# A change to a kernel

A Trainium2 kernel in raw Bass. Each change is traced through the code before it is run; then its result is given, and at the end why.

## The inputs

From the reference program:

~~~python
kernel_name = 'mk_xattn_ffn_d1_seqx_r4_b2c291'
~~~

The reference program's inputs, by name, type and shape:

~~~text
x: float32 [32, 128, 256]
ctx_1024: float32 [32, 128, 256]
itok_BxS_8_8191: int32 [32, 128]
itok_BxS2_1_8191: int32 [32, 128]
mask_BxSxS2_if1: int32 [32, 128, 128]
L0_xattn_W_q: float32 [256, 256]
L0_xattn_W_k: float32 [256, 256]
L0_xattn_W_v: float32 [256, 256]
L0_xattn_W_o: float32 [256, 256]
L0_ffn_W_exp: float32 [256, 1024]
L0_ffn_b_exp: float32 [1024]
L0_ffn_up_weights: float32 [10, 512, 2, 2]
L0_ffn_up_bias: float32 [1024]
L0_ffn_down_weights: float32 [10, 512, 2, 2]
L0_ffn_W_con: float32 [1024, 256]
L0_ffn_b_con: float32 [256]
L0_ffn_down_bias: float32 [256]
~~~

## The kernel

This version passes the check below. Parts that the changes do not touch are left out, as marked.

~~~python
from collections import namedtuple
from functools import partial
from contextlib import ExitStack
import concourse.bass as bass
from concourse import mybir
ALU = mybir.AluOpType
ACT = mybir.ActivationFunctionType
AX_X = mybir.AxisListType.X
F32 = mybir.dt.float32
F32R = mybir.dt.float32r
BF16 = mybir.dt.bfloat16
I32 = mybir.dt.int32
P = 128
BATCHES = 32
DM = 256
KD = DM // P
HEADS, HD = 16, 16
HID = 1024
HC = HID // P
GB = 4
G = BATCHES // GB
GT = GB * P
BLOCK_STAGES = 7
MIX_STAGES = 3
PARTS = 3
# ... lines 26 to 35 left out
FACTOR_AT = [HC * (2 ** (k + 1) - 2) for k in range(BLOCK_STAGES)]
FACTOR_N = HC * (2 ** (BLOCK_STAGES + 1) - 2)
MIX_UP = [(k, blk * 2 * s + sub, blk * 2 * s + sub + s, blk * s + sub)
          for k, s in enumerate((1, 2, 4)) for blk in range(HC // (2 * s)) for sub in range(s)]
MIX_DOWN = [x for k in (2, 1, 0) for x in MIX_UP if x[0] == k]
def build(nc, x, ctx_t, masks, pos, slopes, w_attn, w_exp_t, w_con, up_bias, out_bias,
          up_factors, down_factors, up_mix, down_mix, ones, out):
    part_scr = nc.dram_tensor("part_scr", (2, 2, PARTS, DM, GT), BF16).ap()
    pos_scr = nc.dram_tensor("pos_scr", (2, PARTS, P, GT), BF16).ap()
    max_scr = nc.dram_tensor("max_scr", (GB, PARTS * HEADS, P), BF16).ap()
    with ExitStack() as stack:
        def sb(name, shape, dt=F32):
            return stack.enter_context(nc.sbuf_tensor(name, shape, dt))
        def sem(name):
            return stack.enter_context(nc.semaphore(name))
        def region(name, *lives):
            tensors, size = [], 0
            for n, life in enumerate(lives):
                words = 0
                with ExitStack() as at_start:
                    for m, (shape, dt) in enumerate(life):
                        tensors.append(at_start.enter_context(nc.sbuf_tensor(f"{name}_{n}_{m}", [P, *shape], dt)))
                        count = 1
                        for d in shape:
                            count *= d
                        words += count // 2 if dt == BF16 else count
                size = max(size, words)
            sb(name, [P, size])
            return tensors
        ident = sb("ident", [P, P])
        ident_bf = sb("ident_bf", [P, P], BF16)
        x_all = sb("x_all", [P, BATCHES, DM])
        hid_bias = sb("hid_bias", [P, HC])
        upb = sb("upb", [P, HC])
        bias_sum = sb("bias_sum", [P, DM])
        mixw = [sb(f"mixw{d}", [P, MIX_STAGES, HC // 2, 4]) for d in range(2)]
# ... lines 72 to 76 left out
        row_least = sb("row_least", [P, 1])
        row_masked = sb("row_masked", [P, 1])
        masked = sb("masked", [P, GB], I32)
        mask_squares = x_all[:, BATCHES // 2:, :].rearrange("p b n -> p (b n)")
        all_masks = mask_squares.bitcast(I32)
        w_oh = sb("w_oh", [P, KD, DM], F32R)
        w_ol = sb("w_ol", [P, KD, DM], F32R)
# ... lines 84 to 89 left out
        ah = sb("ah", [P, KD, GT], F32R)
# ... lines 91 to 93 left out
        recip = sb("recip", [P, 2, HEADS])
        attn = sb("attn", [P, GB, DM])
        values_1 = sb("values1", [P, GB, HEADS, VW])
        mix_tmp = sb("mix_tmp", [P, MIX_TMP, DM + 1])
# ... lines 98 to 107 stand in the diff
        stack_ = ((HEADS, GT), BF16)
        (q_stack_0, k_stack_0, values_0, w2h, w2l, gh, gl) = region(
            "attend_mem", [stack_, stack_, ((GB, HEADS, VW), F32)],
            [*[((HC, DM), F32R)] * 2, *[((HID_BUFS, GT), F32R)] * 2])
        (q_stack_1, k_stack_1, wa, posi, posf, posr, posp, slope, outb, gf, x_res, y_out) = region(
            "odd_stack_mem", [stack_, stack_],
            [((4, KD, DM), F32), ((2, GT), I32), ((2, GT), F32), ((2, GT), F32), ((2, PARTS, GT), BF16), ((2,), F32),
             ((2, DM), F32)],
            [((HID_BUFS, GT), F32), *[((GB, DM), F32)] * 2])
# ... lines 117 to 119 left out
        psum = stack.enter_context(nc.psum_tensor("psum", [P, 8, 512], F32))
        wa_in = [sem(f"wa_in{w}") for w in range(4)]
        pos_in = sem("pos_in")
        all_masks_in, squares_done, least_found, rows_found, masked_full, masked_ready = (
            sem(n) for n in ("all_masks_in", "squares_done", "least_found", "rows_found", "masked_full", "masked_ready"))
# ... lines 125 to 137 left out
        pos_val, pos_hi, pos_rest, pos_mid, pos_split = (sem(f"pos_{n}") for n in ("val", "hi", "rest", "mid", "split"))
        pos_stored = sem("pos_stored")
# ... lines 140 to 153 left out
        pair_full = [sem(f"pair_full{c}") for c in range(2)]
        pair_free = [sem(f"pair_free{c}") for c in range(2)]
        turn_full = sem("turn_full")
        turn_free = sem("turn_free")
        pv_full = sem("pv_full")
        pv_free = sem("pv_free")
# ... lines 160 to 167 stand in the diff
            sem(n) for n in ("m_over", "m_zero", "m_safe", "m_hi", "m_rest", "m_mid", "m_split"))
        max_stored = [sem(f"max_stored{b}") for b in range(GB)]
        max_in = [sem(f"max_in{b}") for b in range(GB)]
        den_done = sem("den_done")
# ... lines 172 to 183 left out
        FIRST_STEP, LOOP_STEP, LOOP_TURNS, LAST_STEP = -2, 1, 2, G
        BUTTERFLIES = {G - 2: "down mixes", G - 1: "up mixes", G: "products"}
        def stages(step):
            return [g if 0 <= g < G else None for g in (step, step - 1, step + 2, step + 1)]
        SCORE_T = [("exp", 1, 2 * GB), ("max", 0, 0), ("turn_x", 2, 1), ("query", 2, 1)]
        SCORE = [("max", 0, 2 * GB), ("value", 3, 1), ("output", 1, 1)]
        PAIR = [("key", 3, 1), ("attn", 1, 1)]
# ... lines 191 to 200 left out
        pair_table = counts(PAIR)
# ... lines 202 to 208 left out
        def at(table, name, g):
            value = table[name, g.start]
            if isinstance(g.turn, int) and g.turn == 0 and isinstance(g.n, int):
                return value
            by = table[name, g.start + 2] - value
            return value + by * g.turn
# ... lines 215 to 219 left out
        def wait(eng, s, value):
            if not (isinstance(value, int) and value <= 0):
                eng.wait_ge(s, value)
        def wait_apart(eng, s, value):
            if isinstance(value, int):
                wait(eng, s, value)
            else:
                eng.wait_ge(s, value)
                eng.sem_inc(waits_passed, 1)
# ... lines 229 to 233 left out
        def pipeline(eng, step, begin=0):
            for j in range(begin, LOOP_STEP):
                step(None, *groups(j))
            with eng.Fori(0, LOOP_TURNS) as turn:
# ... lines 238 to 241 left out
        def norm_stats(g, batches):
            xg = x_all[:, bass.ds(GB * g, GB), :]
            for b in batches:
                last = nc.vector.bn_stats(stats[:, b, :], xg[:, b, :])
                if b == GB - 1:
                    last.then_inc(stats_done, 1)
# ... lines 248 to 252 left out
        def norm_apply(dve, g, n, batches=range(GB)):
            xg = x_all[:, bass.ds(GB * g, GB), :]
            if batches[0] == 0:
                dve.wait_ge(rstd_done, n + 1)
            for b in batches:
                last = nc.vector.tensor_scalar(xn[:, b, :], xg[:, b, :], mean_var[:, b, 0:1], rstd[:, b:b + 1],
                                               ALU.subtract, ALU.mult)
                if b == GB - 1:
                    last.then_inc(xn_done, 1)
        def norm_rstd(pool, n):
            wait_apart(pool, var_done, n + 1)
            nc.gpsimd.tensor_scalar(var_eps[:, :], mean_var[:, :, 1], EPS, None, ALU.add).then_inc(eps_done, 1)
            wait_apart(pool, eps_done, n + 1)
            nc.gpsimd.tensor_tensor(rstd[:, :], var_eps[:, :], neg_half[:, :], ALU.pow).then_inc(rstd_done, 1)
        def mixes():
            for d, (bufs, plan) in ((1, ([mix_spare[:, :, 0:DM], down_a], MIX_DOWN)), (0, ([mix_spare, wet], MIX_UP))):
# ... lines 269 to 271 left out
                    wa0, wb0, wa1, wb1 = (0, 1, 2, 3) if d == 0 else (0, 2, 1, 3)
                    yield src, dst, a, b, a, w[:, wa0:wa0 + 1], w[:, wb0:wb0 + 1]
                    yield src, dst, a, b, b, w[:, wa1:wa1 + 1], w[:, wb1:wb1 + 1]
        all_mixes = list(enumerate(mixes()))
# ... lines 276 to 283 stand in the diff
        def mix_source_ready(eng, n):
# ... lines 285 to 291 stand in the diff
                eng.wait_ge(mix_out, n)
        last_block = (BLOCK_STAGES - 1) % 2
        SLOT = [psum[:, 0:2, :], psum[:, 2:4, :]]
        PV, TURN = psum[:, 4, :], psum[:, 5, :]
        PAIR_BANK = [psum[:, 6, :], psum[:, 7, :]]
# ... lines 297 to 300 left out
        made_pieces += [tuple(w[:, c:c + HC // 2, :].rearrange(flat) for w in (w2h, w2l)) for c in (0, HC // 2)]
        def use(s, name, g):
            return at(slot_table[s], name, g)
        def max_use(g, i):
            return (i % 2, use(i % 2, "max", g) + i // 2) if g.start == 0 else (1, use(1, "max", g) + i)
        def bank_is_full(eng, s, name, g, c):
            if c == 0:
                eng.wait_ge(half_full[s], at(half_table[s], name, g) + 1)
            else:
                eng.wait_ge(slot_full[s], use(s, name, g) + 1)
        def round_of(g):
            return g.start // 2 + g.turn
        with nc.Block() as block:
            @block.sync
            def _(sp):
# ... lines 316 to 318 left out
                def load_ctx(g):
                    sp.dma_start(ctx_raw[:], ctx_t[bass.ds(g, 1)].rearrange("g p k n -> p (g k) n"))\
                        .then_inc(ctx_in, 16)
                def store_parts(g, pieces):
                    for n in pieces:
# ... lines 324 to 330 stand in the diff
                def load_max(g, b):
                    wait_apart(sp, max_stored[b], 16 * (g.n + 1))
                    sp.dma_start(q_stack[g.start % 2][SCORE_ROWS:SCORE_ROWS_M, :, b * P:(b + 1) * P],
                                 max_scr[b].rearrange("(a h) n -> a h n", a=PARTS)).then_inc(max_in[b], 16)
                def load_stacks(g, attend, half):
                    r = g.start % 2
                    if half == 0:
                        if g.start == 0:
                            sp.wait_ge(pos_stored, 32)
# ... lines 340 to 346 stand in the diff
                    for side, st, pieces in ((0, q_stack[r], [(0, 0, 3), (3, 0, 2), (5, 0, 1)]),
                                             (1, k_stack[r], [(0, 0, 3), (3, 1, 2), (5, 2, 1)])):
                        scr = part_scr[r, side].rearrange("a (i h) n -> (a i) h n", h=HEADS)
                        for row, part, n in pieces:
                            if side == 0 or n == 1:
                                src = scr[HD * part:HD * (part + n), :, tok]
                            else:
                                src = scr[None, HD * part:HD * (part + 1), :, tok].to_broadcast([n, HD, HEADS, GT // 2])
                            sp.dma_start(st[HD * row:HD * (row + n), :, tok], src).then_inc(stack_in[r][half], 16)
                        row = 6 * HD + (PARTS if side == 0 else 0)
# ... lines 357 to 366 stand in the diff
                        if maxima and store is not None:
                            store_max(maxima, store)
                        if maxima and load is not None:
                            load_max(maxima, load)
                    if project and project.start + 1 < G:
                        load_x(project.n + 1, (project.start + 1) % 2)
                    if value:
                        store_parts(value, (2, 3))
# ... lines 375 to 381 stand in the diff
                    if value:
                        load_stacks(value, attend, 0)
                    with_max(load=0)
# ... lines 385 to 396 left out
                    if g and g.start + 1 < G:
                        for half in range(2):
                            wait_apart(sp, ctx_split[half], g.n + 1)
                        load_ctx(g.n + 1)
# ... lines 401 to 406 stand in the diff
                            wait_apart(sp, stack_in[r][half], 16 * STACK_DMAS * round_of(g))
                        store_parts(g, (0, 1))
                    if butterfly == "down mixes":
                        sp.wait_ge(grow, BLOCK_STAGES - 1)
                        sp.dma_start(factors[:], down_factors).then_inc(factors_in, 16)
# ... lines 412 to 422 left out
                sp.dma_start(all_masks.rearrange("p (g b n) -> p g (b n)", g=G, n=P),
# ... lines 424 to 430 left out
                for r in range(2):
                    for half in range(2):
                        sp.wait_ge(stack_in[r][half], 16 * STACK_DMAS * G // 2)
                for b in range(GB):
                    sp.wait_ge(max_in[b], 16 * G)
            @block.gpsimd
            def _(pool):
# ... lines 438 to 444 left out
                def third_parts(g, pieces):
                    for n in pieces:
                        wait_apart(pool, part2_done, 4 * g.n + n + 1)
                        nc.gpsimd.tensor_tensor(parts[:, n, 2], rest[:, n % 2], parts[:, n, 1], ALU.subtract)\
                            .then_inc(parts_done, 1)
                def split_max(g, b):
# ... lines 451 to 461 left out
                    nc.gpsimd.tensor_tensor(t[:, 3], t[:, 2], m_parts[:, b, 0], ALU.subtract).then_inc(m_rest, 1)
                    wait_apart(pool, m_rest, n)
                    nc.gpsimd.tensor_copy(m_parts[:, b, 1], t[:, 3]).then_inc(m_mid, 1)
                    wait_apart(pool, m_mid, n)
                    nc.gpsimd.tensor_tensor(m_parts[:, b, 2], t[:, 3], m_parts[:, b, 1], ALU.subtract)\
                        .then_inc(m_split, 1)
                def step(butterfly, maxima, attend, project, value):
                    for b in range(GB):
                        if maxima:
                            split_max(maxima, b)
                        if value and b == 0:
                            third_parts(value, (2, 3))
                        if project and b == 1:
                            norm_rstd(pool, project.n)
                    if butterfly == "products":
                        norm_rstd(pool, G)
                    if project and project.start == 0:
                        for r in range(2):
                            nc.gpsimd.memset(values[r][:], 1.0).then_inc(ones_ready, 1)
                    if project:
                        wait_apart(pool, ctx_high, 2 * project.n + 1)
                        nc.gpsimd.tensor_tensor(cl[:, 0], ctx_raw[:, 0], ch[:, 0].bitcast(F32), ALU.subtract)\
                            .then_inc(ctx_split[0], 1)
# ... lines 485 to 488 left out
            def _(act):
# ... lines 490 to 495 left out
                def take_rows(g, b):
                    act.wait_ge(turn_full, turn_at("rows", g, b) + 1)
                    nc.scalar.activation(max_rows[:, b, :], TURN.bitcast(BF16)[0:PARTS * HEADS, 0:P],
                                         ACT.Copy).then_inc(turn_free, 1)
                def take_values(g, c):
                    bank_is_full(act, 1, "value", g, c)
                    out_ = nc.scalar.activation(values[g.start % 2][:, 2 * c:2 * c + 2, :, 0:HD],
                                                SLOT[1][:, c, :].rearrange("p (b h d) -> p b h d", b=2, h=HEADS),
                                                ACT.Copy)
# ... lines 505 to 510 stand in the diff
                        act.wait_ge(pair_full[n - 2], at(pair_table, "key", g) + 1)
                    src = SLOT[0][:, n, :] if n < 2 else PAIR_BANK[n - 2]
                    nc.scalar.activation(parts[:, n, 0], src, ACT.Copy,
                                         scale=HD ** -0.5 if n < 2 else 1.0).then_inc(part1_done, 1)
                def second_part(g, n):
                    s, count = ((rest_done, g.n), (slot_free[0], use(0, "query", g)),
                                *((pair_free[m], at(pair_table, "key", g)) for m in range(2)))[n]
                    act.wait_ge(s, count + 1)
                    nc.scalar.activation(parts[:, n, 1], rest[:, n % 2], ACT.Copy).then_inc(part2_done, 1)
                def take_blocks(n):
                    if n == 0:
                        act.wait_ge(mix_out, N_MIX)
                    act.wait_ge(pre_full, n + 1)
                    nc.scalar.activation(mix_spare[:, 2 * n:2 * n + 2, :], SLOT[0][:, :, 0:DM + 1], ACT.Copy)\
                        .then_inc(pre_free, 1)
                def take_product(n):
                    act.wait_ge(made_full, n + 1)
                    nc.scalar.activation(made_pieces[n][0], SLOT[1].rearrange("p a n -> p (a n)"), ACT.Copy)\
                        .then_inc(made_high, 1)
                for w in range(4):
                    act.wait_ge(wa_in[w], 16)
                    nc.scalar.activation(w_high_part[w][:], wa[:, w], ACT.Copy).then_inc(w_high, 1)
                def step(butterfly, maxima, attend, project, value):
                    if project and project.start == 1:
                        act.wait_ge(all_masks_in, 16)
                        nc.scalar.activation(mask_squares, all_masks, ACT.Square).then_inc(squares_done, 1)
                    for i in range(2 * GB):
# ... lines 538 to 545 left out
                        if maxima and i in (4, 6):
                            take_rows(maxima, i // 2 - 2)
                        for n, (src, dst, a, b, o, wfirst, wsecond) in mix_turn(butterfly, i):
# ... lines 549 to 551 left out
                            nc.scalar.activation(mix_tmp[:, n % MIX_TMP, 0:src.shape[2]], src[:, a, :], ACT.Copy,
                                                 scale=wfirst).then_inc(mix_first, 1)
                        if butterfly == "products" and i in (2, 4):
# ... lines 555 to 559 left out
                    if butterfly == "up mixes":
                        take_product(0)
                    if maxima:
                        take_rows(maxima, 2)
                    if project:
                        for c in range(2):
                            bank_is_full(act, 0, "turn_x", project, c)
                            nc.scalar.activation(xh[:, c, :], SLOT[0][:, c, :], ACT.Copy).then_inc(x_high, 1)
                    if butterfly == "down mixes":
                        take_blocks(0)
                    if butterfly == "up mixes":
                        take_product(1)
                    if butterfly == "products":
                        take_product(4)
                    if value:
# ... lines 575 to 593 stand in the diff
                        second_part(project, 1)
                opening(step)
                pipeline(act, step)
            @block.vector
            def _(dve):
                turned = TURN.rearrange("p (h v) -> p h v", v=VW)
                def reduce_max(g, i):
# ... lines 601 to 603 left out
                    nc.vector.tensor_reduce(neg_max[:, b, s * HH:(s + 1) * HH],
                                            SLOT[slot].rearrange("p a (h n) -> p (a h) n", n=P),
                                            AX_X, ALU.max, negate=True).then_inc(slot_free[slot], 1)
# ... lines 607 to 609 left out
                def normalise(g, b):
# ... lines 611 to 617 left out
                    nc.vector.tensor_tensor(attn[:, b].rearrange("p (h d) -> p h d", d=HD), turned[:, :, 0:HD],
                                            recip[:, b % 2][:, :, None].to_broadcast([P, HEADS, HD]),
                                            ALU.mult).then_inc(turn_free, 1)
                def make_rest(g, n):
                    dve.wait_ge(part1_done, 4 * g.n + n + 1)
                    wait(dve, parts_done, 4 * g.n + n - 1)
                    src = SLOT[0][:, n, :] if n < 2 else PAIR_BANK[n - 2]
                    nc.vector.scalar_tensor_tensor(rest[:, n % 2], src, HD ** -0.5 if n < 2 else 1.0,
                                                   parts[:, n, 0], ALU.mult, ALU.subtract)\
                        .then_inc((rest_done, slot_free[0], *pair_free)[n], 1)
                def grow_blocks(d, k):
                    done = d * (BLOCK_STAGES - 1) + k - 1
                    if k == 1:
                        dve.wait_ge(factors_in, 16 * (d + 1))
                        if d == 1:
                            dve.wait_ge(pre_full, HC // 2)
                        prev = factors[:, 0:FACTOR_AT[1]].rearrange("p (c j) -> p c j", c=HC)
                    else:
                        dve.wait_ge(grow, done)
                        prev = blocks[(k - 1) % 2].rearrange("p c j -> p (c j)")[:, 0:HC * 2 ** k]\
                            .rearrange("p (c j) -> p c j", c=HC)
                    n = 2 ** k
                    fac = factors[:, FACTOR_AT[k]:FACTOR_AT[k] + 2 * HC * n].rearrange("p (c o j) -> p c o j", c=HC, o=2)
                    dst = blocks[k % 2].rearrange("p c j -> p (c j)")[:, 0:2 * HC * n].rearrange(
                        "p (c o j) -> p c o j", c=HC, o=2)
                    nc.vector.tensor_tensor(dst, prev[:, :, None, :].to_broadcast([P, HC, 2, n]), fac, ALU.mult)\
                        .then_inc(grow, 1)
                def split_product_low(n):
                    dve.wait_ge(made_high, n + 1)
                    high, low = made_pieces[n]
                    nc.vector.tensor_tensor(low, SLOT[1].rearrange("p a n -> p (a n)"), high.bitcast(F32), ALU.subtract)\
                        .then_inc(made_free, 1)
                def split_weight(w):
                    dve.wait_ge(w_high, w + 1)
                    nc.vector.tensor_tensor(w_low_part[w][:], wa[:, w], w_high_part[w][:].bitcast(F32), ALU.subtract)\
                        .then_inc(w_split, 1)
                def split_positions():
                    dve.wait_ge(pos_in, 48)
                    for side in range(2):
                        nc.vector.tensor_scalar(posf[:, side], posi[:, side], slope[:, side:side + 1], None,
                                                ALU.mult).then_inc(pos_val, 1)
                    dve.wait_ge(pos_val, 2)
                    nc.vector.tensor_copy(posp[:, :, 0], posf[:]).then_inc(pos_hi, 1)
                    dve.wait_ge(pos_hi, 1)
                    nc.vector.tensor_tensor(posr[:], posf[:], posp[:, :, 0], ALU.subtract).then_inc(pos_rest, 1)
                    dve.wait_ge(pos_rest, 1)
                    nc.vector.tensor_copy(posp[:, :, 1], posr[:]).then_inc(pos_mid, 1)
                    dve.wait_ge(pos_mid, 1)
                    nc.vector.tensor_tensor(bias_sum[:], outb[:, 0], outb[:, 1], ALU.add).then_inc(bias_ready, 1)
                    nc.vector.tensor_tensor(posp[:, :, 2], posr[:], posp[:, :, 1], ALU.subtract).then_inc(pos_split, 1)
                def step(butterfly, maxima, attend, project, value):
                    if project:
                        dve.wait_ge(x_in[project.start % 2], 16 * (round_of(project) + 1))
# ... lines 671 to 692 stand in the diff
                            nc.vector.scalar_tensor_tensor(dst[:, o, :], src[:, b, :], wsecond,
                                                           mix_tmp[:, n % MIX_TMP, 0:src.shape[2]], ALU.mult,
                                                           ALU.add).then_inc(mix_out, 1)
                        if butterfly == "down mixes":
                            for k in {6: (1, 2, 3), 7: (4, 5)}.get(i, ()):
                                grow_blocks(0, k)
                        if butterfly == "products" and i == 0:
                            dve.wait_ge(mix_out, 2 * N_MIX)
                            nc.vector.tensor_tensor(hid_bias[:], wet[:, :, DM], upb[:], ALU.add).then_inc(bias_ready, 1)
                        if butterfly == "products" and i == 4:
                            split_product_low(3)
                        if butterfly == "products" and i == 2:
                            norm_stats(0, range(GB))
                            norm_measure(dve, G)
                        if butterfly == "products" and i == 6:
                            norm_apply(dve, 0, G)
                    if attend:
                        take_heads(attend, GB - 1)
                    if butterfly == "products":
                        split_product_low(4)
                    if butterfly == "down mixes":
                        grow_blocks(0, BLOCK_STAGES - 1)
                    if butterfly == "up mixes":
# ... lines 716 to 718 left out
                    if butterfly == "up mixes":
                        split_product_low(1)
                    if project:
                        if project.start == 0:
                            split_weight(1)
                        for c in range(2):
                            dve.wait_ge(x_high, 2 * project.n + c + 1)
                            low = nc.vector.tensor_tensor(xl[:, c, :], SLOT[0][:, c, :], xh[:, c, :].bitcast(F32),
# ... lines 727 to 741 stand in the diff
                    if value:
                        dve.wait_ge(mask_in, 16 * (value.n + 1))
                        nc.vector.tensor_scalar(mask_add[value.start % 2][:], mask_raw[:], 0.0, MASKED,
                                                ALU.is_equal, ALU.mult).then_inc(mask_ready, 1)
# ... lines 746 to 751 left out
                    if attend:
                        for c in range(2):
                            bank_is_full(dve, 1, "output", attend, c)
                            xg = x_all[:, bass.ds(GB * attend.n + 2 * c, 2), :].rearrange("p b n -> p (b n)")
                            out_ = nc.vector.tensor_tensor(xg, SLOT[1][:, c, :], xg, ALU.add)
# ... lines 757 to 764 stand in the diff
                nc.vector.tensor_scalar(masked[:], TURN[:, 0:GB], -2.0, None, ALU.mult).then_inc(masked_ready, 1)
                pipeline(dve, step)
            @block.tensor
            def _(pe):
                pe.wait_ge(ident_ready, 4)
                def score_half(slot, count, r, i, rows, transposed, with_masks):
                    b, s = divmod(i, 2)
                    wait(pe, slot_free[slot], count)
# ... lines 773 to 797 left out
                def turn_heads(g, b):
                    pe.wait_ge(pv_free, 4 * g.n + b + 1)
                    wait(pe, turn_free, turn_at("heads", g, b))
# ... lines 801 to 804 left out
                def turn_attn(g, b):
                    pe.wait_ge(turn_free, turn_at("heads", g, b) + 1)
                    for c in range(2):
                        if b == 0:
                            wait(pe, pair_free[c], at(pair_table, "attn", g))
                        last = nc.tensor.transpose(PAIR_BANK[c][:, b * P:(b + 1) * P],
                                                   attn[:, b, c * P:(c + 1) * P], ident[:, :])
                        if b == GB - 1:
                            last.then_inc(pair_full[c], 1)
# ... lines 814 to 819 left out
                def turn_others(maxima, attend, i):
                    if maxima and i in (4, 6, 8):
                        turn_max(maxima, i // 2 - 2)
# ... lines 823 to 830 left out
                def tokens_product(name, g, c, a_h, a_l, w):
                    if c == 0:
                        wait(pe, slot_free[1], use(1, name, g))
                        if g.start == 0:
                            pe.wait_ge(w_split, w + 1)
                    for j in range(2):
                        tok = slice((2 * c + j) * P, (2 * c + j + 1) * P)
                        last = split_product(SLOT[1][:, c, j * DM:(j + 1) * DM],
# ... lines 839 to 845 left out
                def turn_tokens(g):
                    pe.wait_ge(xn_done, g.n + 1)
                    wait(pe, slot_free[0], use(0, "turn_x", g))
                    for c in range(2):
                        for b in range(GB):
                            last = nc.tensor.transpose(SLOT[0][:, c, b * P:(b + 1) * P], xn[:, b, c * P:(c + 1) * P],
                                                       ident[:, :])
                        last.then_inc((half_full, slot_full)[c][0], 1)
                def exp_blocks(g, n):
# ... lines 855 to 860 left out
                    for c in range(2):
                        last = nc.tensor.matmul(SLOT[0][:, c, 0:DM + 1], blocks[last_block][:, 2 * n + c, :],
                                                wet[:, 2 * n + c, :], start=True, stop=True)
                    last.then_inc(pre_full, 1)
                def make_product(g, n):
                    if n in (0, 2):
                        pe.wait_ge(slot_free[1], use(1, "output", g))
                        if n == 0:
                            pe.wait_ge(mix_out, 2 * N_MIX)
# ... lines 870 to 875 left out
                    for q in range(2):
                        for j in range(4 if n < 3 else 2):
                            if n < 2:
                                last = nc.tensor.transpose(SLOT[1][:, q, j * P:(j + 1) * P],
                                                           wet[:, 4 * q + j, n * P:(n + 1) * P], ident[:, :])
# ... lines 881 to 883 left out
                            else:
                                c = 4 * (n - 3) + 2 * q + j
                                last = nc.tensor.matmul(SLOT[1][:, q, j * DM:(j + 1) * DM], blocks[1 - last_block][:, c, :],
                                                        down_a[:, c, :], start=(j == 0), stop=True, skip_group_check=True)
                    last.then_inc(made_full, 1)
                def step(with_masks, butterfly, maxima, attend, project, value):
                    if butterfly == "up mixes":
                        pe.wait_ge(pre_free, HC // 2)
                    if maxima and maxima.start == 0:
                        pe.wait_ge(ones_in[0], 32)
                    if maxima and maxima.start == 1:
                        pe.wait_ge(ones_in[1], 32)
                    if maxima:
                        pe.wait_ge(mask_ready, maxima.n + 1)
                    for i in range(2 * GB + 3):
# ... lines 899 to 903 left out
                        if maxima and i < 2 * GB:
                            if i % GB == 0:
                                pe.wait_ge(stack_in[maxima.start % 2][i // GB], 16 * STACK_DMAS * (round_of(maxima) + 1))
                            score_half(*max_use(maxima, i), maxima.start % 2, i, SCORE_ROWS, False, with_masks)
                        if value and i < 2:
                            if i == 0:
                                for c in range(2):
                                    pe.wait_ge(ctx_split[c], value.n + 1)
                                if value.start == 0:
# ... lines 913 to 918 stand in the diff
                            turn_max(attend, GB - 1)
                        if i < 2 * GB:
                            turn_others(maxima, attend, i)
                        if attend and 1 <= i <= 2 * GB:
                            weigh(attend, i - 1)
                        if butterfly == "products" and i in (2, 4, 8):
                            make_product(attend, {2: 2, 4: 3, 8: 4}[i])
                        if butterfly == "up mixes" and 2 * GB <= i < 2 * GB + 2:
                            make_product(attend, i - 2 * GB)
                        if butterfly == "down mixes" and i > 2 * GB:
                            exp_blocks(attend, i - 2 * GB - 1)
                        if value and i == 2 * GB:
# ... lines 931 to 938 stand in the diff
                        pe.wait_ge(slot_free[0], use(0, "query", project))
                        if project.start == 0:
                            pe.wait_ge(w_split, 1)
                        for m in range(2):
                            projection(SLOT[0][:, m, :], m, 0, xh, xl).then_inc((half_full, slot_full)[m][0], 1)
                    if butterfly == "down mixes":
                        exp_blocks(attend, 2)
                    if attend:
                        if butterfly == "up mixes":
                            pe.wait_ge(made_free, 2)
                        if butterfly == "products":
                            pe.wait_ge(made_free, 4)
                        for c in range(2):
                            pe.wait_ge(pair_free[c], at(pair_table, "attn", attend) + 1)
                        for c in range(2):
                            tokens_product("output", attend, c, ah, al, 3)
                    if butterfly == "down mixes":
# ... lines 956 to 970 left out
        with nc.Block() as block:
            @block.sync
            def _(sp):
                with sp.Fori(0, G) as g:
                    wait_apart(sp, y_done, 2 * g + 2)
                    sp.dma_start(out[bass.ds(GB * g, GB)].rearrange("b p n -> p b n"), y_out[:]).then_inc(stored, 16)
                sp.wait_ge(stored, 16 * G)
            @block.gpsimd
            def _(pool):
                def residual(g):
                    wait_apart(pool, stored, 16 * g)
                    nc.gpsimd.tensor_tensor(x_res[:], x_all[:, bass.ds(GB * g, GB), :],
                                            bias_sum[:, None, :].to_broadcast([P, GB, DM]), ALU.add)\
                        .then_inc(res_ready, 1)
                residual(0)
                with pool.Fori(1, G) as g:
                    norm_rstd(pool, g + G)
                    residual(g)
            @block.scalar
            def _(act):
                def take_tokens(g):
                    for c in range(2):
                        act.wait_ge(t_full[c], g + 1)
                        nc.scalar.activation(xh[:, c, :], T[c], ACT.Copy).then_inc(t_high, 1)
                def hidden(g):
                    for c in range(HC):
# ... lines 997 to 1004 left out
                with act.Fori(0, G - 1) as g:
                    hidden(g)
                    take_tokens(g + 1)
                hidden(G - 1)
            @block.vector
            def _(dve):
                def split_tokens(g):
                    for c in range(2):
                        dve.wait_ge(t_high, 2 * g + c + 1)
                        nc.vector.tensor_tensor(xl[:, c, :], T[c], xh[:, c, :].bitcast(F32), ALU.subtract)\
                            .then_inc(t_free[c], 1)
                def hidden(g, chunks):
                    for c in chunks:
                        dve.wait_ge(g_done, 8 * g + c + 1)
                        buf = c % HID_BUFS
                        nc.vector.tensor_tensor(gl[:, buf], gf[:, buf], gh[:, buf].bitcast(F32), ALU.subtract)\
# ... lines 1021 to 1029 left out
                with dve.Fori(0, G - 1) as g:
                    hidden(g, range(2))
                    norm_stats(g + 1, range(GB))
                    norm_measure(dve, g + 1 + G)
                    hidden(g, range(2, 5))
                    norm_apply(dve, g + 1, g + 1 + G)
                    hidden(g, range(5, HC))
                    split_tokens(g + 1)
                    finish(g)
                hidden(G - 1, range(HC))
                finish(G - 1)
            @block.tensor
            def _(pe):
                def turn_tokens(g):
                    pe.wait_ge(xn_done, g + 1 + G)
                    for c in range(2):
                        wait(pe, t_free[c], g)
                        for b in range(GB):
                            last = nc.tensor.transpose(T[c][:, b * P:(b + 1) * P], xn[:, b, c * P:(c + 1) * P],
                                                       ident[:, :])
                        last.then_inc(t_full[c], 1)
# ... lines 1051 to 1061 left out
                def down(g, c):
                    pe.wait_ge(g_split, 8 * g + c + 1)
                    for b in range(GB):
                        tok = slice(b * P, (b + 1) * P)
                        for i, (t, w) in enumerate(((gh, w2h), (gl, w2h), (gh, w2l))):
                            last = nc.tensor.matmul(Y[b // 2][:, (b % 2) * DM:(b % 2 + 1) * DM], t[:, c % HID_BUFS, tok],
                                                    w[:, c, :], start=(c == 0 and i == 0 and b % 2 == 0),
                                                    stop=(c == HC - 1 and i == 2), skip_group_check=True)
                    last.then_inc(ffn_used, 1)
                def group_ffn(g, ahead):
                    for c in range(2):
                        pe.wait_ge(t_free[c], g + 1)
                    for c in range(HC):
                        up(g, c)
                        if c >= LAG and c < HC - 1:
                            down(g, c - LAG)
                    if ahead:
                        turn_tokens(g + 1)
                    for c in range(HC - 1 - LAG, HC):
                        down(g, c)
                turn_tokens(0)
                with pe.Fori(0, G - 1) as g:
                    group_ffn(g, True)
                group_ffn(G - 1, False)
def _mix_weights(w, np):
    out = np.empty((P, MIX_STAGES, HC // 2, 4), w.dtype)
# ... lines 1088 to 1090 left out
def _block_factors(w, np):
    i = np.arange(P)[:, None, None, None]
    c = np.arange(HC)[None, :, None, None]
# ... lines 1094 to 1100 left out
def kernel(x, ctx_1024, itok_BxS_8_8191, itok_BxS2_1_8191, mask_BxSxS2_if1, L0_xattn_W_q, L0_xattn_W_k,
# ... lines 1102 to 1108 left out
    mask = arr(mask_BxSxS2_if1).reshape(G, GB, P, P)
    pos = np.stack([arr(itok_BxS_8_8191), arr(itok_BxS2_1_8191)], 0).reshape(2, G, 1, GT)
# ... lines 1111 to 1114 left out
    def side_order(w):
        return w.T.reshape(DM, HEADS, HD).transpose(0, 2, 1).reshape(DM, DM)
    weights = [side_order(arr(L0_xattn_W_q)), side_order(arr(L0_xattn_W_k)), arr(L0_xattn_W_v).T, arr(L0_xattn_W_o).T]
    arrays = {
        "x": arr(x),
        "ctx_t": arr(ctx_1024).reshape(G, GT, KD, P).transpose(0, 3, 2, 1),
        "masks": np.stack([mask.transpose(0, 2, 1, 3), mask.transpose(0, 3, 1, 2)], 2),
        "pos": np.broadcast_to(pos, (2, G, HEADS, GT)).reshape(2, P, GT).transpose(1, 0, 2),
        "slopes": np.tile(np.stack([-slope, slope], 1), (G, 1)),
# ... lines 1124 to 1126 left out
        "up_bias": arr(L0_ffn_up_bias).reshape(HC, P).T,
        "out_bias": np.broadcast_to(np.stack([arr(L0_ffn_b_con), arr(L0_ffn_down_bias)]), (P, 2, DM)),
# ... lines 1129 to 1138 left out
    args.append(nc.dram_tensor("out_x", (BATCHES, P, DM), F32, kind="ExternalOutput").ap())
# ... lines 1140 to 1142 left out
~~~

## The check

Each version is built for the chip and then run in the instruction-level simulator with its race detector on. The run must end, and the outputs must be finite and agree with the reference within bounds. A version can fail by a data race, a semaphore race, a deadlock, NaN or inf, wrong values, a read of memory that it has not written, or a refusal by the build. The simulator fills memory that was never written with NaN and refuses most reads of bytes that still belong to an earlier tile.

## Change 1, to the kernel above

~~~diff
--- before.py
+++ after.py
@@ -98,10 +98,10 @@
         tokens = ((KD, GT), F32R)
         weight = ((KD, DM), F32R)
         (xn, xh, xl, rest, ctx_raw, parts, w_qh, w_ql, w_kh, w_kl,
-         mix_spare, factors, wet, down_a, block0, block1) = region(
+         mix_spare, down_a, factors, wet, block0, block1) = region(
             "project_mem",
             [((GB, DM), F32), tokens, tokens, ((2, GT), F32), ((KD, GT), F32), ((4, PARTS, GT), BF16), *[weight] * 4],
-            [((HC, DM + 1), F32), ((FACTOR_N,), F32), ((HC, DM + 1), F32), ((HC, DM), F32), *[((HC, P), F32)] * 2])
+            [((HC, DM + 1), F32), ((HC, DM), F32), ((FACTOR_N,), F32), ((HC, DM + 1), F32), *[((HC, P), F32)] * 2])
         blocks = [block0, block1]
         (w_vh, w_vl, ch, cl, mask_raw, w1h, w1l) = region(
             "value_mem", [weight, weight, tokens, tokens, ((2, GB, P), I32)], [((KD, HID), F32R)] * 2)
@@ -160,8 +160,9 @@
         x_high, a_high, ctx_high = (
             sem(n) for n in ("x_high", "a_high", "ctx_high"))
         ctx_split = [sem(f"ctx_split{c}") for c in range(2)]
-        part1_done, rest_done, part2_done, parts_done, parts_stored = (
-            sem(n) for n in ("part1_done", "rest_done", "part2_done", "parts_done", "parts_stored"))
+        part1_done, rest_done, part2_done, parts_done = (
+            sem(n) for n in ("part1_done", "rest_done", "part2_done", "parts_done"))
+        parts_stored = [sem(f"{side}_parts_stored") for side in ("q", "k")]
         mask_ready = sem("mask_ready")
         stack_in = [[sem(f"stack_in{r}{half}") for half in range(2)] for r in range(2)]
         m_over, m_zero, m_safe, m_hi, m_rest, m_mid, m_split = (
@@ -276,8 +277,8 @@
         N_MIX = len(all_mixes) // 2
         STAGE_MIX = N_MIX // MIX_STAGES
         def mix_turn(butterfly, i):
-            if butterfly == "down mixes" and i >= 3:
-                return all_mixes[5 * (i - 3):min(5 * (i - 2), N_MIX)]
+            if butterfly == "down mixes" and i >= 4:
+                return all_mixes[6 * (i - 4):6 * (i - 3)]
             if butterfly == "up mixes":
                 return all_mixes[N_MIX + 3 * i:N_MIX + 3 * (i + 1)]
             return []
@@ -285,7 +286,7 @@
             if n == 0:
                 eng.wait_ge(small_in, 48)
                 eng.wait_ge(wc_in, 16)
-                eng.wait_ge(parts_stored, 64 * G)
+                eng.wait_ge(parts_done, 4 * G)
             elif n == N_MIX:
                 eng.wait_ge(pre_free, HC // 2)
             elif n % STAGE_MIX == 0:
@@ -324,7 +325,7 @@
                         wait_apart(sp, parts_done, 4 * g.n + n + 1)
                         side, m = n // 2, n % 2
                         sp.dma_start(part_scr[g.start % 2, side, :, m * P:(m + 1) * P, :].rearrange("a p n -> p a n"),
-                                     parts[:, n]).then_inc(parts_stored, 16)
+                                     parts[:, n]).then_inc(parts_stored[side], 16)
                 def store_max(g, b):
                     wait_apart(sp, turn_free, turn_at("rows", g, b) + 1)
                     sp.dma_start(max_scr[b], max_rows[:, b, :]).then_inc(max_stored[b], 16)
@@ -340,7 +341,8 @@
                         if g.start == 1:
                             sp.wait_ge(w_split, 4)
                             load_ones(1)
-                        wait_apart(sp, parts_stored, 64 * (g.n + 1))
+                        for side in range(2):
+                            wait_apart(sp, parts_stored[side], 32 * (g.n + 1))
                     if attend is not None:
                         wait_apart(sp, slot_full[0], use(0, "exp", attend) + GB * (half + 1))
                     tok = HALF_TOKENS[half]
@@ -357,10 +359,6 @@
                         sp.dma_start(st[row:row + PARTS, :, tok], pos_scr[side][:, bass.ds(HEADS * g.n, HEADS), tok])\
                             .then_inc(stack_in[r][half], 16)
                 def step(butterfly, maxima, attend, project, value):
-                    if project and project.start == 1:
-                        sp.wait_ge(pos_split, 1)
-                        for side in range(2):
-                            sp.dma_start(pos_scr[side].rearrange("a p n -> p a n"), posp[:, side]).then_inc(pos_stored, 16)
                     if attend:
                         store_max(attend, GB - 1)
                     def with_max(store=None, load=None):
@@ -375,7 +373,7 @@
                     if attend:
                         load_max(attend, GB - 1)
                     if butterfly == "down mixes":
-                        sp.wait_ge(parts_stored, 64 * G)
+                        sp.wait_ge(parts_stored[1], 32 * G)
                         sp.dma_start(factors[:], up_factors).then_inc(factors_in, 16)
                         sp.dma_start(wet[:], w_exp_t).then_inc(wet_in, 16)
                     with_max(store=0)
@@ -401,6 +399,10 @@
                     if g and g.start == G - 1:
                         sp.wait_ge(slot_full[0], use(0, "query", g) + 1)
                         sp.dma_start(mix_spare[:, :, 0:DM], w_con).then_inc(wc_in, 16)
+                    if project and project.start == 0:
+                        sp.wait_ge(pos_split, 1)
+                        for side in range(2):
+                            sp.dma_start(pos_scr[side].rearrange("a p n -> p a n"), posp[:, side]).then_inc(pos_stored, 16)
                     if g:
                         r = g.start % 2
                         for half in range(2):
@@ -505,6 +507,8 @@
                     if c == 1:
                         out_.then_inc(slot_free[1], 1)
                 def first_part(g, n):
+                    if n % 2 == 0:
+                        wait(act, parts_stored[n // 2], 32 * g.n)
                     if n < 2:
                         bank_is_full(act, 0, "query", g, n)
                     else:
@@ -575,19 +579,18 @@
                         take_values(value, 1)
                     if butterfly == "down mixes":
                         take_blocks(1)
+                    if attend:
+                        for c in range(2):
+                            act.wait_ge(pair_full[c], at(pair_table, "attn", attend) + 1)
+                            nc.scalar.activation(ah[:, c, :], PAIR_BANK[c], ACT.Copy).then_inc(a_high, 1)
                     if project:
                         act.wait_ge(ctx_in, 16 * (project.n + 1))
                         for c in range(2):
                             nc.scalar.activation(ch[:, c], ctx_raw[:, c], ACT.Copy).then_inc(ctx_high, 1)
-                    if attend:
-                        for c in range(2):
-                            act.wait_ge(pair_full[c], at(pair_table, "attn", attend) + 1)
-                            nc.scalar.activation(ah[:, c, :], PAIR_BANK[c], ACT.Copy).then_inc(a_high, 1)
                     if butterfly == "down mixes":
                         take_blocks(2)
                         take_blocks(3)
                     if project:
-                        wait(act, parts_stored, 64 * project.n)
                         first_part(project, 0)
                         first_part(project, 1)
                         second_part(project, 0)
@@ -671,22 +674,24 @@
                     for i in range(2 * GB):
                         if maxima:
                             reduce_max(maxima, i)
+                        if project and not maxima and i == 1:
+                            norm_apply(dve, project.n, project.n)
                         if value and i in (1, 2):
                             make_rest(value, i + 1)
                         if attend and i >= 3 and i % 2:
                             normalise(attend, (i - 3) // 2)
                         if attend and i >= 2 and i % 2 == 0:
                             take_heads(attend, i // 2 - 1)
-                        if project and i < GB:
+                        if project and maxima and i < GB:
                             norm_stats(project.n, [i])
-                        if project and i == GB:
+                        if project and i == (GB if maxima else 0):
+                            if not maxima:
+                                norm_stats(project.n, range(GB))
                             norm_measure(dve, project.n)
                             if project.start == 0:
                                 split_weight(0)
-                        if project and i >= 6:
+                        if project and maxima and i >= 6:
                             norm_apply(dve, project.n, project.n, range(2 * i - 12, 2 * i - 10))
-                        if project and project.start == 1 and i == 7:
-                            split_positions()
                         for n, (src, dst, a, b, o, wfirst, wsecond) in mix_turn(butterfly, i):
                             mix_source_ready(dve, n)
                             dve.wait_ge(mix_first, n + 1)
@@ -727,15 +732,20 @@
                                                           ALU.subtract)
                             if c == 1:
                                 low.then_inc(slot_free[0], 1)
-                    if project:
-                        dve.wait_ge(ctx_high, 2 * project.n + 2)
-                        nc.vector.tensor_tensor(cl[:, 1], ctx_raw[:, 1], ch[:, 1].bitcast(F32), ALU.subtract)\
-                            .then_inc(ctx_split[1], 1)
                     if attend:
                         for c in range(2):
                             dve.wait_ge(a_high, 2 * attend.n + c + 1)
                             nc.vector.tensor_tensor(al[:, c, :], PAIR_BANK[c], ah[:, c, :].bitcast(F32),
                                                     ALU.subtract).then_inc(pair_free[c], 1)
+                    if project:
+                        dve.wait_ge(ctx_high, 2 * project.n + 2)
+                        nc.vector.tensor_tensor(cl[:, 1], ctx_raw[:, 1], ch[:, 1].bitcast(F32), ALU.subtract)\
+                            .then_inc(ctx_split[1], 1)
+                        if project.start == 0:
+                            split_positions()
+                        if project.start == 1:
+                            dve.wait_ge(squares_done, 1)
+                            nc.vector.tensor_reduce(row_least[:], mask_squares, AX_X, ALU.min).then_inc(least_found, 1)
                     if butterfly == "up mixes":
                         for k in range(1, BLOCK_STAGES):
                             grow_blocks(1, k)
@@ -757,8 +767,6 @@
                             if c == 1:
                                 out_.then_inc(slot_free[1], 1)
                 opening(step)
-                dve.wait_ge(squares_done, 1)
-                nc.vector.tensor_reduce(row_least[:], mask_squares, AX_X, ALU.min).then_inc(least_found, 1)
                 dve.wait_ge(least_found, 1)
                 nc.vector.tensor_scalar(row_masked[:], row_least[:], 0.0, None, ALU.is_equal).then_inc(rows_found, 1)
                 dve.wait_ge(masked_full, 1)
@@ -913,6 +921,8 @@
                                     pe.wait_ge(w_split, 2)
                             wait(pe, pair_free[i], at(pair_table, "key", value))
                             projection(PAIR_BANK[i], i, 1, ch, cl).then_inc(pair_full[i], 1)
+                        if project and i == 2 * GB + 1:
+                            turn_tokens(project)
                         if attend and s == 1 and b >= 1:
                             turn_heads(attend, b - 1)
                         if attend and i == 0:
@@ -931,8 +941,6 @@
                             tokens_product("value", value, 0, ch, cl, 2)
                         if i >= 2 * GB:
                             turn_others(maxima, attend, i)
-                        if project and i == 2 * GB + 1:
-                            turn_tokens(project)
                         if value and i == 2 * GB + 1:
                             tokens_product("value", value, 1, ch, cl, 2)
                     if project:
~~~

### Trace

1. The hunks in order.
 - Region `project_mem`: second life becomes mix_spare, down_a, factors, wet, blocks.
 - `parts_stored` splits into two semaphores, q and k.
 - `mix_turn`: six mixes per trip from i = 4.
 - `mix_source_ready`: waits `parts_done` instead of `parts_stored`.
 - `store_parts`: increments `parts_stored[side]`.
 - `load_stacks`: waits on both sides.
 - sp: the position store moves from project 1 to the end of project 0's step.
 - sp "down mixes": waits only `parts_stored[1]` before the factors and wet DMAs.
 - `first_part`: waits per side; the old wait before project goes.
 - ACT: `ah` before `ch`. DVE: `al` before `cl[:, 1]`.
 - DVE: norms run early when there is no maxima; `split_positions` and the `row_least` reduction move.
 - PE: `turn_tokens` moves up within i = 9.

2. Layout of `project_mem` in words per partition. First life: xn 0–1024, xh –2048, xl –3072, rest –4096, ctx_raw –5120, parts 5120–8192, w_qh to w_kl 8192–10240. One piece of parts is 3·512/2 = 768 words: parts[0] 5120–5888, parts[1] –6656, parts[2] –7424, parts[3] –8192. FACTOR_N = 8·254 = 2032. The new second life is mix_spare 0–2056, down_a 2056–4104, factors 4104–6136, wet 6136–8192, blocks 8192–10240. The total stays at 10240.

3. Does `mix_source_ready` lose a needed order? The down mixes write mix_spare and down_a, 0–4104, over xn, xh, xl, rest and 8 words of ctx_raw, but no longer over parts. `parts_done` at 4·8 = 32 means the pool has read the last `rest`; the query pieces were projected from xh and xl, and the key pieces from ch and cl, which come after `ctx_split`. Each tenant of 0–4104 is finished. The DMA readers of parts are not touched by the mixes. Closed by `pe.wait_ge(ctx_split[c], value.n + 1)` and the pool's increment.

4. Mix count: 12 entries, two yields each, so N_MIX = 24. Trips i = 4, 5, 6, 7 return 0:6, 6:12, 12:18, 18:24. ACT and DVE use the same function, so the counts match.

5. Semaphore counts: two DMAs of 16 per side per group give 32. For group 0, `wait(...)` of 0 is skipped. For project 3, `first_part(3, 0)` needs 96 on q, while group 3's q stores need `parts_done`, which follows that very write; no later increment can fill the count. The key side, n = 2, is alike. In `load_stacks`, group g's wait for 32(g+1) on q is issued on sp before `store_parts(g + 1, (0, 1))` at the end of that step. No semaphore race here.

6. Is every parts write ordered after the store DMA that read it? For ACT's pieces 0 and 1, `parts_stored[0]` ≥ 32·g covers q; pieces 2 and 3 have `parts_stored[1]`. That covers both sides in the first life.

7. The second life's first writers of parts are two DMAs on sp at step G−2 = 6. There, stages gives maxima 6, attend 5, project None, value 7. The factors DMA writes 4104–6136, over parts[0] entirely and the first 248 words of parts[1]. The wet DMA writes 6136–8192, over the rest of parts[1] and all of parts[2] and parts[3]. So both overlap the query pieces of group 7.
 Those were sent by `store_parts(g, (0, 1))` at the end of step 5, with increments on `parts_stored[0]`, bringing it to 256.

8. Does anything order those two reads before the factors DMA? The sp order in step 6 is: `store_parts(value, (2, 3))`, `load_max(attend, GB - 1)`, `sp.wait_ge(parts_stored[1], 32 * G)`, factors, wet, and only later `load_stacks(value, attend, 0)`, which waits q at 32·8. The last earlier q wait on sp was in step 5, for value 6, at 32·7 = 224. ACT's last q wait, `first_part(7, 0)`, is also 224. The waits in `store_parts` are on `parts_done`, which counts pool writes, not DMA reads. The stack waits before the q stores concern earlier loads. No printed semaphore path carries q = 256 to the factors DMA; the old `64 * G` did.

9. Can queue order stand in? The Trainium skill's DMA page says that within one queue of one SDMA engine a later completed descriptor implies earlier ones finished reading, yet also that completion is not FIFO per issuing engine, and that the completion semaphore is the ordering a kernel author has. Both stores span 128 partitions, so on silicon the k completion might happen to cover the q reads. A detector that orders by semaphores sees an SBUF read and a later DMA write with nothing between them. The passing code guards each buffer by the semaphore of the DMA that used it, which suggests that the detector asks for this.

10. Position move: `split_positions` waits pos_in 48 at the end of DVE's step −2; sp waits `pos_split` after `load_ctx` in the same step. `load_ctx` needs `ctx_split[1]`, which DVE increments just before. The issue of the position loads stands in left-out lines. The stores to pos_scr still precede `sp.wait_ge(pos_stored, 32)`. No cycle shows.

11. Norms without maxima: at i = 0 all stats then measure, at i = 1 apply, which waits `rstd_done` from the pool. The pool's trip b = 1 needs only `var_done`. `row_least` reads `mask_squares` after `squares_done`, which ACT raises at the start of step −1; no cycle.

12. `ah`/`ch` and `al`/`cl` swaps: `ah` waits for `turn_attn`, which needs DVE `normalise`, not `ctx_split`. `turn_tokens` at i = 9 needs xn_done and slot 0 freed by exps already issued by i = 7; DVE's norm_apply at i = 6, 7 needs turn_heads no later than PE i = 7. Those waits can be met.

13. Weighing: counts, mixes and reordered waits hold on the printed lines. The one open place is step 8: the factors and wet DMAs over parts[0] and parts[1] without the q-side wait. The forecast is a data race reported there; the doubt is whether the simulator credits order on the sp queue.

Verdict before the run: it fails with a data race (chance of passing: 36 in 100).

### Result

The version deadlocked.

~~~text
DeadlockException: Deadlock detected!
simulate(): machine quiescent with 23 timeline(s) still parked — deadlock:
  core 0 I-1203: parked on SemWait { wait: SyncWait { sync_type: semaphore, id: 154, ant_name: Some("pair_free0"), wait_mode: sem_ge_imm, wait_value: Some(1), wait_reg: None }, receive_overhead_ns: 8 }
  core 0 I-1875: parked on SemWait { wait: SyncWait { sync_type: semaphore, id: 144, ant_name: Some("rstd_done"), wait_mode: sem_ge_imm, wait_value: Some(2), wait_reg: None }, receive_overhead_ns: 7 }
  core 0 I-2858: parked on SemWait { wait: SyncWait { sync_type: semaphore, id: 145, ant_name: Some("xn_done"), wait_mode: sem_ge_imm, wait_value: Some(2), wait_reg: None }, receive_overhead_ns: 12 }
  core 0 I-607: parked on SemWait { wait: SyncWait { sync_type: semaphore, id: 167, ant_name: Some("part2_done"), wait_mode: sem_ge_imm, wait_value: Some(3), wait_reg: None }, receive_overhead_ns: 35 }
[cut]
~~~

## Trying a fix

The message, which is cut, closes a ring of waits in step -1, where `project` is group 1, `value` is group 0 and `maxima` is None. `rstd_done` at 2 is the Vector engine in `norm_apply` at `i == 1`. The pool raises it in `norm_rstd` at b = 1, behind `third_parts(value, (2, 3))`, parked on `part2_done` at 0 + 2 + 1 = 3. That increment is `second_part(value, 2)` on the Scalar engine, parked on `pair_free0` at 1. Only `make_rest(value, 2)` raises it, and it follows the parked `norm_apply`. `xn_done` at 2 is `turn_tokens`, a consequence. The new `i == 1` line sets it off. `third_parts` also needs piece 3, whose rest is made at i = 2, so the apply must follow both. Moving it to `i == 3` keeps the early norm and leaves the pool's order alone.

~~~diff
--- before.py
+++ after.py
@@ -675,5 +675,5 @@
                         if maxima:
                             reduce_max(maxima, i)
-                        if project and not maxima and i == 1:
+                        if project and not maxima and i == 3:
                             norm_apply(dve, project.n, project.n)
                         if value and i in (1, 2):
~~~

At i = 3 both key rests of group 0 have been issued, so the pool can finish `third_parts` and reach `norm_rstd`. Counts and space stay the same, and step -2 has no `value` to wait for. The risk is a fault hidden behind the deadlock, chiefly the factors and wet writes over the query pieces. The key stores follow the query stores on the same queue with the same partition split, so their full count should cover those reads. Chance of passing: 83 in 100.

The patched version passed the check.

The run confirms that `norm_apply` placed after both key rests ends the deadlock; the patched version was not run on a chip. The patch cures the fault and gives up two trips of the early apply. Calling `norm_rstd` ahead of `third_parts` on the pool when there is no `maxima` should break the ring too. The call of `second_part(value, 2)` stands in left-out lines; the message places that wait by its name and count. "Only `make_rest(value, 2)` raises it" holds for this step: the `al` subtraction also increments `pair_free[c]`, but under `if attend`, which is None here.

## Why change 1 failed

The deciding rule is that a wait on an in-order engine cannot be met when the increment it needs depends on work that the same engine issues later. The orders come from the code; the Trainium skill's page on debugging hangs lists an unsatisfiable set of waits as a cause of kernel hangs. Before the change, every step with a `project` applied the norm in trips 6 and 7, at `if project and i >= 6:`, after the key rests of trips 1 and 2. A chip would be expected to hang too (not run).

The trace in hindsight. Step 11 went wrong: "The pool's trip b = 1 needs only `var_done`." It assumed that the pool reaches b = 1 freely, without following `if value and b == 0:` just above it. Group 0 is not yet a value at step −2, so the first apply is safe; step −1 was not traced by hand. Writing down the Vector engine's order there and following `part2_done` back through `second_part` would have shown the ring. Step 12 weighed `norm_apply` at i = 6, 7, which no longer holds without maxima, so its "Those waits can be met" is false for step −1. Step 13 repeated the slip with "reordered waits hold", and step 8 was not the one open place.

Steps 8 and 9 led to a forecast of a race at the factors and wet DMAs. The patched version keeps those lines, and the detector reported no race there. Within one queue of one DMA engine a later packet's write comes after an earlier packet's read. The key stores follow the query stores on sp with the same shape, so the wait on `parts_stored[1]` likely covers those reads, by the rule that step 9 quoted and set aside. Its "with nothing between them" is then false: the semaphore writes of the key stores stand between the query reads and the factors DMA. The chip's behaviour there is not run.

To carry over. When a wait is moved earlier on one engine, list what that engine now does only afterwards, and follow the producer's own earlier waits in every kind of step, the warm-up steps included, to see whether they need any of it.
